# Router gating moved to the transposed side of the expert step, with retuned dealing of the row-max units

A Trainium2 kernel in raw Bass, reviewed for correctness before it was run.

## The reference

~~~python
import numpy as np
import jax
import jax.numpy as jnp
def _softmax(x, axis=-1):
    return jax.nn.softmax(x, axis=axis)
def _gelu(x):
    return jax.nn.gelu(x, approximate=True)
def _silu(x):
    return jax.nn.silu(x)
def _sigmoid(x):
    return jax.nn.sigmoid(x)
def _layernorm(x, axis=-1, eps=1e-05):
    m = jnp.mean(x, axis=axis, keepdims=True)
    v = jnp.var(x, axis=axis, keepdims=True)
    return (x - m) / jnp.sqrt(v + eps)
def _scatter_add(tgt, idx, src, axis=0):
    return tgt.at[idx].add(src)
def _segment_sum(src, seg, n):
    return jax.ops.segment_sum(src, seg, n)
kernel_name = 'mk_seq_preln_d1_jaxref_r8_043018'
def setup_inputs(seed: int=0):
    np.random.seed(seed)
    _w = jnp.asarray
    def _L0_attn_setup():
        import jax, jax.numpy as jnp
        import numpy as np
        import math
        B, L, D, H = (32, 64, 512, 32)
        HD = D // H
        key = jax.random.key(seed)
        ks = jax.random.split(key, 9)
        s = 1.0 / math.sqrt(D)
        return {'x': jax.random.normal(ks[0], (B, L, D), jnp.float32), 'Wq': jax.random.normal(ks[1], (D, D), jnp.float32) * s, 'bq': jax.random.normal(ks[2], (D,), jnp.float32) * s, 'Wk': jax.random.normal(ks[3], (D, D), jnp.float32) * s, 'bk': jax.random.normal(ks[4], (D,), jnp.float32) * s, 'Wv': jax.random.normal(ks[5], (D, D), jnp.float32) * s, 'bv': jax.random.normal(ks[6], (D,), jnp.float32) * s, 'Wo': jax.random.normal(ks[7], (D, D), jnp.float32) * s, 'bo': jax.random.normal(ks[8], (D,), jnp.float32) * s}
    _L0_attn_in = _L0_attn_setup()
    def _L0_ffn_setup():
        import jax, jax.numpy as jnp
        import numpy as np
        B_, S, D = (4, 512, 512)
        E, R, O = (8, 16, 512)
        TOP_K = 2
        SCALING = 8.0 / R
        key = jax.random.key(seed)
        ks = jax.random.split(key, 5)
        x = jax.random.normal(ks[0], (B_, S, D), dtype=jnp.float32)
        router_w = jax.random.normal(ks[1], (E, D), dtype=jnp.float32) * (1.0 / np.sqrt(D))
        router_b = jax.random.normal(ks[2], (E,), dtype=jnp.float32) * 0.01
        A = jax.random.normal(ks[3], (E, R, D), dtype=jnp.float32) * (1.0 / np.sqrt(D))
        Bm = jax.random.normal(ks[4], (E, O, R), dtype=jnp.float32) * 0.02
        return {'x': x, 'router_w': router_w, 'router_b': router_b, 'A': A, 'Bm': Bm}
    _L0_ffn_in = _L0_ffn_setup()
    _d = {'L0_attn_x': _L0_attn_in['x'], 'L0_attn_Wq': _L0_attn_in['Wq'], 'L0_attn_bq': _L0_attn_in['bq'], 'L0_attn_Wk': _L0_attn_in['Wk'], 'L0_attn_bk': _L0_attn_in['bk'], 'L0_attn_Wv': _L0_attn_in['Wv'], 'L0_attn_bv': _L0_attn_in['bv'], 'L0_attn_Wo': _L0_attn_in['Wo'], 'L0_attn_bo': _L0_attn_in['bo'], 'L0_ffn_router_w': _L0_ffn_in['router_w'], 'L0_ffn_router_b': _L0_ffn_in['router_b'], 'L0_ffn_A': _L0_ffn_in['A'], 'L0_ffn_Bm': _L0_ffn_in['Bm']}
    _x0 = _d['L0_attn_x']
    _d['L0_attn_x'] = jax.random.normal(jax.random.fold_in(jax.random.key(seed), 1), (2, 1024, 512), dtype=_x0.dtype)
    del _x0
    return _d
def reference(L0_attn_x, L0_attn_Wq, L0_attn_bq, L0_attn_Wk, L0_attn_bk, L0_attn_Wv, L0_attn_bv, L0_attn_Wo, L0_attn_bo, L0_ffn_router_w, L0_ffn_router_b, L0_ffn_A, L0_ffn_Bm):
    def _L0_attn_ref(x, Wq, bq, Wk, bk, Wv, bv, Wo, bo):
        import jax, jax.numpy as jnp
        import numpy as np
        import math
        B, L, D, H = (32, 64, 512, 32)
        HD = D // H
        b, l, d = x.shape
        h, hd = (H, HD)
        q = (x @ Wq.T + bq).reshape(b, l, h, hd).transpose(0, 2, 1, 3)
        k = (x @ Wk.T + bk).reshape(b, l, h, hd).transpose(0, 2, 1, 3)
        v = (x @ Wv.T + bv).reshape(b, l, h, hd).transpose(0, 2, 1, 3)
        scores = jnp.einsum('bhqd,bhkd->bhqk', q, k) / math.sqrt(hd)
        causal = jnp.tril(jnp.ones((l, l), bool))
        scores = jnp.where(causal, scores, -jnp.inf)
        att = jax.nn.softmax(scores, axis=-1)
        out = jnp.einsum('bhqk,bhkd->bhqd', att, v)
        out = out.transpose(0, 2, 1, 3).reshape(b, l, d)
        return out @ Wo.T + bo
    def _L0_ffn_ref(x, router_w, router_b, A, Bm):
        import jax, jax.numpy as jnp
        import numpy as np
        B_, S, D = (4, 512, 512)
        E, R, O = (8, 16, 512)
        TOP_K = 2
        SCALING = 8.0 / R
        flat = x.reshape(-1, x.shape[-1])
        N = flat.shape[0]
        logits = flat @ router_w.T + router_b
        probs = jax.nn.softmax(logits, axis=-1)
        topv, topi = jax.lax.top_k(probs, TOP_K)
        gates = topv / jnp.sum(topv, axis=-1, keepdims=True)
        w = jnp.zeros((N, E), dtype=flat.dtype).at[jnp.arange(N)[:, None], topi].add(gates)
        h = jnp.einsum('nd,erd->ner', flat, A)
        hw = h * w[:, :, None]
        out = jnp.einsum('ner,eor->no', hw, Bm) * SCALING
        return out.reshape(*x.shape[:-1], O)
    x = L0_attn_x
    x = x + _L0_attn_ref(_layernorm(x, axis=-1), L0_attn_Wq, L0_attn_bq, L0_attn_Wk, L0_attn_bk, L0_attn_Wv, L0_attn_bv, L0_attn_Wo, L0_attn_bo)
    x = x + _L0_ffn_ref(_layernorm(x, axis=-1), L0_ffn_router_w, L0_ffn_router_b, L0_ffn_A, L0_ffn_Bm)
    return x
_drawn_inputs = setup_inputs
def setup_inputs(seed=0):
    import zlib
    import numpy as np
    out = dict(_drawn_inputs(seed))
    spreads = {}
    factors = {'L0_attn_bq': 8.0, 'L0_attn_bk': 8.0, 'L0_ffn_router_b': 8.0}
    for name, (base, spread) in spreads.items():
        noise = np.random.default_rng([zlib.crc32(name.encode()), seed]).standard_normal(out[name].shape)
        drawn = base * np.exp(spread * noise) if base else spread * noise
        out[name] = jnp.asarray(drawn.astype(out[name].dtype))
    for name, factor in factors.items():
        out[name] = (out[name] * factor).astype(out[name].dtype)
    return out
~~~

## The kernel before

This version passed the check below.

Parts that the change does not touch are left out, as marked.

~~~python
from contextlib import ExitStack
import concourse.bass as bass
from concourse import mybir
ALU = mybir.AluOpType
ACT = mybir.ActivationFunctionType
AX = mybir.AxisListType
F32 = mybir.dt.float32
BF16 = mybir.dt.bfloat16
P = 128
BATCH, L, D = 2, 1024, 512
H, HD = 32, 16
E, R, TOP = 8, 16, 2
ER = E * R
LORA_SCALE = 8.0 / R
EPS = 1e-5
Q_SCALE = HD ** -0.5
TT = L // P
KC = D // P
HG = 4
NG = H // HG
CH = 512
NCH = L // CH
TPC = CH // P
SLOT = P // HG
NEG = -1e30
LOW = -3e38
PARTS = 3
Q_PART = (0, 0, 0, 1, 1, 2)
K_PART = (0, 1, 2, 0, 1, 0)
TERMS = HD * len(Q_PART)
MROWS = 2
STEPS = [(c, kb, CH - P * max(0, kb - TPC * c)) for c in range(NCH) for kb in range(TPC * (c + 1))]
NS = len(STEPS)
DIAG = [kb >= TPC * c for c, kb, _ in STEPS]
ND = sum(DIAG)
LAST = [max(s for s in range(NS) if STEPS[s][0] == c) for c in range(NCH)]
UNITS = []
for _i in (0, 7, 1, 6, 2, 5, 3, 4):
    for _j in range(HG):
        for _c in range(_i // TPC):
            UNITS.append((_i, _j, _c * CH, CH, False))
        UNITS.append((_i, _j, (_i // TPC) * CH, P * (_i % TPC + 1), True))
NU = len(UNITS)
DIAG_UNITS = [v for v in range(NU) if UNITS[v][4]]
PV_LAG = 2
NSPLIT = 2 * KC * NCH
STACK_DMAS = 2 * len(Q_PART)
BODY = 3
LOOPS = (NG - 2) // BODY
UNIT_STEPS = 9
EARLY = 9
def cut(units, steps):
    step_cost = [STEPS[s][2] + P for s in steps]
    unit_cost = [UNITS[v][3] + P for v in units]
    dealt, v = {}, 0
    for x, s in enumerate(steps):
        start = v
        while v < len(units) and sum(unit_cost[:v + 1]) * sum(step_cost) <= sum(unit_cost) * sum(step_cost[:x + 1]):
            v += 1
        dealt[s] = units[start:v]
    assert v == len(units)
    return dealt
DEALT = {**cut(range(EARLY, NU), range(UNIT_STEPS)), **cut(range(EARLY), range(UNIT_STEPS, NS))}
def units_of(s):
    return [("unit" if s < UNIT_STEPS else "early", v) for v in DEALT[s]]
LAST_UNIT_STEP = UNIT_STEPS - 1
OT_PREV_STEP, OT_STEP, MT_STEP = PV_LAG, LAST[0] + PV_LAG + 1, LAST_UNIT_STEP + 1
RING = 3
MT_PLACE = 3
def step_items(s):
    items = units_of(s)
    return items[:MT_PLACE] + ["max rows"] + items[MT_PLACE:] if s == MT_STEP else items
RING_ITEMS = [x for s in range(NS) for x in step_items(s)]
SUMS_BEFORE = {step_items(s + 1)[-1]: s + 1 for s in (OT_PREV_STEP, OT_STEP)}
HEAD_ITEMS = NU + 1 + EARLY
GROUP_ITEMS = len(RING_ITEMS)
RING_ROW = HEAD_ITEMS + (NG - 1) * GROUP_ITEMS
# ... lines 78 to 82 left out
def pair_items(first):
    items = []
    for s in range(NS):
        items += [("scores", s, 0), ("scores", s, 1)]
        if s == OT_PREV_STEP and not first:
            items.append("out of the group before")
        if s == OT_STEP:
            items.append("out")
    return items
PAIR_GROUP = 2 * NS + NCH
PAIR_ROW = NG * PAIR_GROUP
assert PAIR_GROUP % 2 == 0
def pair_base(g, first):
    return 0 if first else g * PAIR_GROUP - 1
def pair_slot(k, first):
    return (pair_base(1, first) + k) % 2
def unit_places(first):
    if first:
        places = {v: v - EARLY for v in range(EARLY)}
    else:
        places = {v: RING_ITEMS.index(("early", v)) - GROUP_ITEMS for v in range(EARLY)}
    places.update({x[1]: k for k, x in enumerate(RING_ITEMS) if x[0] == "unit"})
    return places
ROUTER_OPS = 22
RT_EXP = 3
PB = 3
XR = 4
JUNK = 2
PROJ_BANK, PROJ_BANKS = 2, 4
ST_BANK = 2
NPROJ = NSPLIT + TT
LAPS = [len(range(r, NG, BODY)) for r in range(BODY)]
POOL_CONSTS = 9
VEC_CONSTS = 3 + E
FIRST_MAX, LAST_MAX = NSPLIT // KC + 5, NPROJ - 4
def head_items(u):
    if FIRST_MAX <= u <= LAST_MAX:
        n, k = LAST_MAX + 1 - FIRST_MAX, u - FIRST_MAX
        return [("unit", v) for v in range(NU * k // n, NU * (k + 1) // n)]
    if u == LAST_MAX + 1:
        return ["max rows"]
    n, k = NPROJ - 2 - LAST_MAX, u - LAST_MAX - 2
    return [("early", v) for v in range(EARLY * k // n, EARLY * (k + 1) // n)] if k >= 0 else []
def split_unit(u):
    return u // (2 * NCH), u % 2, u // 2 % NCH
# ... lines 128 to 131 left out
def block_kernel(nc, x, wq, bq, wk, bk, wv, bv, wo, bo, rw, rb, la, lb, out):
    parts = nc.dram_tensor("qk_parts", [BATCH, 2, PARTS, D, L], BF16).ap()
    with ExitStack() as ctx:
        def sb(name, shape, dt=F32):
            return ctx.enter_context(nc.sbuf_tensor(name, shape, dt))
        def sem(name):
            return ctx.enter_context(nc.semaphore(name))
        ident = sb("ident", [P, P])
        ident_b = sb("ident_b", [P, P], BF16)
        strip = sb("strip", [P, CH])
        w_sb = {n: sb(f"w{n}_sb", [P, KC, D]) for n in "qkvo"}
        la_sb = sb("la_sb", [P, KC, ER + E])
        lb_sb = sb("lb_sb", [P, D])
        bias_qk = sb("bias_qk", [P, 2, KC])
# ... lines 146 to 161 left out
        split = sb("split", [P, 2, PARTS, CH], BF16)
        v_sb = sb("v_sb", [P, TT, D])
        x2 = v_sb
        vg = sb("vg", [P, BODY, TT, HG, SLOT])
        qs = sb("qs", [P, BODY, HG, L], BF16)
        ks = sb("ks", [P, BODY, HG, L], BF16)
        mx = sb("mx", [P, BODY, NCH, HG * TT])
        mf = sb("mf", [P, HG * TT])
        mb = sb("mb", [P, P], BF16)
        mt = sb("mt", [P, P], BF16)
        junk = sb("junk", [P, JUNK, CH], BF16)
        pt = sb("pt", [P, PB, HG, CH])
        oT = sb("oT", [P, NCH, CH])
        rden = sb("rden", [P, NCH, HG * TPC])
        turned = sb("turned", [P, NCH, CH])
        attT = sb("attT", [P, 2, KC, P])
        x2T = att[:, :, :].rearrange("p t (k c) -> p t k c", k=KC)
        pt_flat = pt[:, :, :, :].rearrange("p a b c -> p (a b c)")
        hw = pt_flat[:, 0:TT * ER].rearrange("p (t n) -> p t n", t=TT)
        hwT = sb("hwT", [P, 2, TPC, P])
        rt = sb("rt", [P, 7, TT, E])
        rs = sb("rs", [P, 8, TT])
        banks = ctx.enter_context(nc.psum_tensor("banks", [P, 8, CH], F32))
        O_BANK = 6
        LOGIT_BANK, H_BANK = 6, 2
        RING_BANKS = (0, 1, 7)
        s_w = {n: sem(f"w_{n}_loaded") for n in "qkvo"}
        s_w0 = {n: sem(f"w_{n}_first_tile_loaded") for n in "qk"}
        s_small = sem("small_loaded")
        s_x = [sem(f"x_loaded{i}") for i in range(XR)]
        s_parts = [sem(f"parts_written{k}") for k in range(4)]
        s_stack = [sem(f"stack_loaded{i}") for i in range(BODY)]
        s_mrow = sem("max_rows_loaded")
        s_y = sem("y_stored")
        s_pool = sem("pool_consts")
        s_vec = sem("vector_consts")
        s_bias = sem("biases_loaded")
# ... lines 199 to 216 left out
        s_mf = sem("row_max")
        s_m1 = sem("row_max_part1")
        s_mb = sem("row_max_parts")
        s_pair = sem("pair_filled")
        s_pair_free = sem("pair_emptied")
        s_mask = sem("probs_masked")
        s_vg = sem("v_group_copied")
        s_pv = sem("pv_done")
        s_ot = sem("out_T_copied")
        s_rd = sem("denominators_inverted")
        s_on = sem("out_normalised")
        s_aT = sem("att_transposed")
        s_aTc = sem("att_T_copied")
        s_xb = sem("x_plus_bias")
        s_wo = sem("att_projected")
        s_x2 = sem("x2_ready")
        s_lg = sem("router_logits")
        s_h = sem("experts_down")
        s_rt = sem("router_step")
        s_re = sem("router_exp")
        s_hw = sem("h_gated")
        s_hT = sem("hw_transposed")
        s_hTc = sem("hw_T_copied")
        s_up = sem("experts_up")
        s_out = sem("y_ready")
        SMALL = 16 * 6
        def group_loop(eng, b, group):
            group(b * NG, 0, 0, True, False)
            with eng.Fori(0, LOOPS) as k:
                for q in range(BODY):
                    g = k * BODY + (1 + q)
                    group(b * NG + g, g, (1 + q) % BODY, False, False)
            group(b * NG + (NG - 1), NG - 1, (NG - 1) % BODY, False, True)
        block = ctx.enter_context(nc.Block())
        @block.sync
        def _(sp):
            def load_weight(n, w):
                sp.dma_start(w_sb[n][:, :, :], w.rearrange("(k p) n -> p k n", p=P)).then_inc(s_w[n], 16)
            w_view = {n: w.rearrange("(k p) n -> p k n", p=P) for n, w in zip("qk", (wq, wk))}
            sp.wait_ge(s_x[1], 16)
            for n in "qk":
# ... lines 258 to 261 left out
            for row, src in ((bv_row, bv), (bo_row, bo), (rb_row, rb)):
                n = src.shape[0]
                sp.dma_start(row[:, :], src.rearrange("(a n) -> a n", a=1).to_broadcast([P, n])).then_inc(s_small, 16)
            sp.dma_start(la_sb[:, :, 0:ER], la.rearrange("(k p) n -> p k n", p=P)).then_inc(s_small, 16)
            sp.dma_start(la_sb[:, :, ER:ER + E], rw.rearrange("(k p) n -> p k n", p=P)).then_inc(s_small, 16)
            sp.dma_start(lb_sb[:, :], lb).then_inc(s_small, 16)
            load_weight("v", wv)
            load_weight("o", wo)
            sp.wait_ge(s_vec, VEC_CONSTS)
            for i in range(BODY):
                first = 1 if i == 0 else 0
                sp.dma_start(ks[TERMS:TERMS + MROWS, i, first:HG, :],
                               ks[TERMS:TERMS + MROWS, 0, 0, :].unsqueeze(1).to_broadcast([MROWS, HG - first, L])
                               ).then_inc(s_neg, 16)
            with sp.Fori(0, BATCH) as b:
# ... lines 277 to 284 left out
                def load_block(g, r, k):
                    w, n = k // len(Q_PART), k % len(Q_PART)
                    dst, part = ((qs, Q_PART[n]), (ks, K_PART[n]))[w]
                    src = parts_b[0, w, part, bass.ds(g * (HG * HD), HG * HD), :]
# ... lines 289 to 331 left out
        def _(pool):
            pool.memset(ident[:, :], 0.0).then_inc(s_pool, 1)
            pool.memset(ident_b[:, :], 0.0).then_inc(s_pool, 1)
            pool.memset(strip[:, :], 0.0).then_inc(s_pool, 1)
# ... lines 336 to 345 left out
            with pool.Fori(0, BATCH) as b:
# ... lines 347 to 359 left out
                def normalise(n, g, c, k):
# ... lines 361 to 365 left out
                    pool.tensor_tensor(out=dst.rearrange("p t (j d) -> p t j d", j=HG), in0=src[:, :, :, 0:HD],
                                       in1=inverse.unsqueeze(3).to_broadcast([P, TPC, HG, HD]),
                                       op=ALU.mult).then_inc(s_on, 1)
                def group(n, g, r, first, last):
                    items, base = pair_items(first), pair_base(g, first)
                    for s in range(NS):
# ... lines 372 to 375 left out
                        if DIAG[s]:
                            pool.wait_ge(s_pair_free, b * PAIR_ROW + base + items.index(("scores", s, 1)) + 1)
                            pool.nop(nofuse=True)
                            blk = pt[:, s % PB, :, 0:P]
# ... lines 380 to 394 left out
        def _(act):
            act.dma_start(bias_qk[:, 0, :], bq).then_inc(s_bias, 16)
            act.dma_start(bias_qk[:, 1, :], bk).then_inc(s_bias, 16)
            act.wait_ge(s_bias, 2 * 16)
            act.activation(bias_q[:, :], bias_qk[:, 0, :], ACT.Copy, scale=Q_SCALE).then_inc(s_bias_q, 1)
            act.wait_ge(s_bias_q, 1)
            with act.Fori(0, BATCH) as b:
                def copy_transposed(i):
                    act.wait_ge(s_xT, b * (2 * TT) + (i + 1))
                    act.activation(xhT[:, :, i * P:(i + 1) * P], banks[:, i % 2, :].rearrange("p (k c) -> p k c", k=KC),
                                   ACT.Copy).then_inc(s_xTc, 1)
                x_b = x[bass.ds(b, 1)]
                def load_x(i):
# ... lines 408 to 416 left out
                for u in range(NSPLIT):
# ... lines 418 to 421 left out
                    if u >= 2:
                        act.wait_ge(s_q3, b * NSPLIT + (u - 1))
                        act.wait_ge(s_parts[(u - 2) % 4], b * (16 * NSPLIT // 4) + 16 * ((u - 2) // 4 + 1))
                    src = banks[:, PROJ_BANK + u % PROJ_BANKS, :]
                    bias, scale = (bias_q[:, t:t + 1], Q_SCALE) if w == 0 else (bias_qk[:, 1, t:t + 1], 1.0)
                    act.activation(qf[:, u % 2, :], src, ACT.Identity, bias=bias,
# ... lines 428 to 430 left out
                def copy_out(n, c):
                    act.wait_ge(s_pv, n * NS + (LAST[c] + 1))
                    act.activation(oT[:, c, :], banks[:, O_BANK, :], ACT.Copy).then_inc(s_ot, 1)
                def copy_turned(n, c, k, slot):
                    act.wait_ge(s_pair, b * PAIR_ROW + k + 1)
                    act.activation(turned[:, c, :], banks[:, ST_BANK + 2 * slot, :], ACT.Copy).then_inc(s_pair_free, 1)
                def group(n, g, r, first, last):
                    items, base = pair_items(first), pair_base(g, first)
                    for s, (c, kb, w) in enumerate(STEPS):
                        for hp in range(2):
                            k = items.index(("scores", s, hp))
                            bank = ST_BANK + 2 * pair_slot(k, first)
                            act.wait_ge(s_pair, b * PAIR_ROW + base + k + 1)
                            if not (first and s < PB):
                                act.wait_ge(s_pv, n * NS + (s - PB + 1))
                            act.activation(pt[:, s % PB, 2 * hp:2 * hp + 2, 0:w],
                                           banks[:, bank:bank + 2, 0:w], ACT.Exp).then_inc(s_pair_free, 1)
                            if hp == 0 and s == PV_LAG - 1 and not first:
                                copy_out(n - 1, 1)
                            if hp == 0 and s == LAST[0] + PV_LAG:
                                copy_out(n, 0)
                        if s == OT_PREV_STEP and not first:
                            k = items.index("out of the group before")
                            act.wait_ge(s_on, n * NCH - 1)
                            copy_turned(n - 1, 1, base + k, pair_slot(k, first))
                        if s == OT_STEP:
                            k = items.index("out")
                            if not first:
                                act.wait_ge(s_on, n * NCH - 1)
                            copy_turned(n, 0, base + k, pair_slot(k, first))
                group_loop(act, b, group)
                copy_out(b * NG + (NG - 1), 1)
                act.wait_ge(s_on, b * (NG * NCH) + (NG * NCH - 2))
                copy_turned(b * NG + (NG - 1), 1, PAIR_ROW - 1, (PAIR_ROW - 1) % 2)
                for i in range(TT + 3):
                    if i < TT:
                        act.wait_ge(s_aT, b * TT + (i + 1))
                        if i >= 2:
                            act.wait_ge(s_wo, b * TT + (i - 1))
                        act.activation(attT[:, i % 2, :, :], banks[:, i % 2, :].rearrange("p (k c) -> p k c", k=KC),
                                       ACT.Copy).then_inc(s_aTc, 1)
                    if 0 <= i - 3 < TT:
                        a = i - 3
                        act.wait_ge(s_xT, b * (2 * TT) + (TT + a + 1))
                        act.activation(x2T[:, a, :, :], banks[:, 4 + a % 2, :].rearrange("p (k c) -> p k c", k=KC),
                                       ACT.Copy).then_inc(s_xTc, 1)
                act.wait_ge(s_rt, b * ROUTER_OPS + RT_EXP)
                act.activation(rt[:, 2, :, :], rt[:, 1, :, :], ACT.Exp).then_inc(s_re, 1)
                for q in range(TT // TPC):
                    act.wait_ge(s_hT, b * (TT // TPC) + (q + 1))
                    act.activation(hwT[:, q, :, :], banks[:, q, :].rearrange("p (t c) -> p t c", t=TPC),
                                   ACT.Copy).then_inc(s_hTc, 1)
                act.wait_ge(s_x2, b * TT + TT)
        @block.vector
        def _(dve):
            dve.memset(mx[:, :, :, :], LOW).then_inc(s_vec, 1)
            dve.memset(mb[:, :], 0.0).then_inc(s_vec, 1)
            dve.memset(ks[TERMS:TERMS + MROWS, 0, 0, :], -1.0).then_inc(s_vec, 1)
            for e in range(E):
                dve.memset(rank[:, :, e:e + 1], float(E - e)).then_inc(s_vec, 1)
            dve.nop(nofuse=True).then_inc(s_y, 1)
            dve.wait_ge(s_vec, VEC_CONSTS)
            dve.wait_ge(s_pool, POOL_CONSTS)
            with dve.Fori(0, BATCH) as b:
                def moments(src, m):
                    k = m % 2
                    dve.bn_stats(ln_stat[:, k, :], src).then_inc(s_stat, 1)
                    dve.wait_ge(s_stat, b * (2 * TT) + (m + 1))
                    dve.nop(nofuse=True)
                    dve.bn_aggr(ln_mv[:, k, :], ln_stat[:, k, :]).then_inc(s_aggr, 1)
                    dve.wait_ge(s_aggr, b * (2 * TT) + (m + 1))
                    dve.tensor_scalar(ln_var[:, k:k + 1], ln_mv[:, k, 1:2], EPS, None, ALU.add).then_inc(s_var, 1)
                def normed(src, i, m):
# ... lines 504 to 507 left out
                    dve.tensor_scalar(xh[:, k, :], src, ln_mv[:, k, 0:1], ln_rstd[:, k:k + 1],
                                      ALU.subtract, ALU.mult).then_inc(s_xh, 1)
                for i in range(TT + 1):
                    if i < TT:
# ... lines 512 to 517 left out
                def unit_max(rr, v, base, at, slot):
                    i, j, k0, w, diag = UNITS[v]
                    dst = mx[:, rr, k0 // CH, j * TT + i:j * TT + i + 1]
                    bank = banks[:, RING_BANKS[slot(at[v])], :]
                    filled(base + at[v])
                    if diag:
# ... lines 524 to 543 left out
                def copy_max_rows(k, slot):
                    filled(k)
                    dve.tensor_copy(mt[0:MROWS * HG * TT, :],
                                    banks[0:MROWS * HG * TT, RING_BANKS[slot], :].bitcast(BF16)[:, 0:P]).then_inc(s_emptied, 1)
                def invert_sums(n, c, k):
                    dve.wait_ge(s_pair_free, b * PAIR_ROW + k + 1)
# ... lines 550 to 566 left out
                def copy_v(i):
                    def add_bias():
# ... lines 569 to 571 left out
                        dve.wait_ge(s_proj, b * NPROJ + (NSPLIT + i + 1))
                        dve.tensor_tensor(out=v_sb[:, i, :], in0=banks[:, PROJ_BANK + (NSPLIT + i) % PROJ_BANKS, :],
                                          in1=bv_row[:, :], op=ALU.add).then_inc(s_v, 1)
                    return [add_bias]
                own = {v: v for v in range(NU)}
                for u in range(NPROJ + 1):
# ... lines 578 to 583 left out
                    for k in range(max(len(jobs), len(items))):
                        if k < len(jobs):
                            jobs[k]()
                        if k >= len(items):
                            continue
                        if items[k] == "max rows":
                            copy_max_rows(NU, NU % RING)
                        elif items[k][0] == "unit":
                            unit_max(0, items[k][1], 0, own, lambda at: at % RING)
                            if items[k][1] == NU - 1:
                                for operation in max_parts(b * NG, 0, 0, own):
                                    operation()
                        else:
                            unit_max(1, items[k][1], NU + 1, own, lambda at: (NU + 1 + at) % RING)
                def group(n, g, r, first, last):
                    pairs, pbase = pair_items(first), pair_base(g, first)
# ... lines 600 to 630 left out
                for i in range(TT + 1):
                    if i < TT:
                        dve.wait_ge(s_wo, b * TT + (i + 1))
                        dve.wait_ge(s_xb, b * TT + (i + 1))
                        dve.tensor_tensor(out=x2[:, i, :], in0=banks[:, 2 + i % 2, :], in1=x_in[:, i % XR, :],
                                          op=ALU.add).then_inc(s_x2, 1)
                        dve.wait_ge(s_x2, b * TT + (i + 1))
# ... lines 638 to 641 left out
                def link(ins):
                    steps[0] += 1
                    ins.then_inc(s_rt, 1)
                    dve.wait_ge(s_rt, b * ROUTER_OPS + steps[0])
                def over_experts(x):
                    return x.unsqueeze(2).to_broadcast([P, TT, E])
                def each(out, a, b_, op):
                    link(dve.tensor_tensor(out=out, in0=a, in1=b_, op=op))
                def row(n):
                    return rs[:, n, :]
                logits, shifted, expd, probs, tmp, first_hot, second_hot = (rt[:, n, :, :] for n in range(7))
                big, z, rz, p1, f1, p2, f2, rg = (row(n) for n in range(8))
                dve.wait_ge(s_lg, b * TT + TT)
                each(logits, banks[:, LOGIT_BANK, 0:TT * E].rearrange("p (t e) -> p t e", t=TT), rb_row[:, :].unsqueeze(1).to_broadcast([P, TT, E]), ALU.add)
                link(dve.tensor_reduce(big, logits, AX.X, ALU.max))
                each(shifted, logits, over_experts(big), ALU.subtract)
                assert steps[0] == RT_EXP
                dve.wait_ge(s_re, b + 1)
                link(dve.tensor_reduce(z, expd, AX.X, ALU.add))
                link(dve.reciprocal(rz, z))
                each(probs, expd, over_experts(rz), ALU.mult)
                def take_best(src, best, mark, hot):
                    link(dve.tensor_reduce(best, src, AX.X, ALU.max))
                    each(tmp, src, over_experts(best), ALU.is_equal)
                    each(tmp, tmp, rank[:, :, :], ALU.mult)
                    link(dve.tensor_reduce(mark, tmp, AX.X, ALU.max))
                    each(hot, tmp, over_experts(mark), ALU.is_equal)
                take_best(probs, p1, f1, first_hot)
                link(dve.scalar_tensor_tensor(out=shifted, in0=first_hot, scalar=-2.0, in1=probs, op0=ALU.mult, op1=ALU.add))
                take_best(shifted, p2, f2, second_hot)
                each(rg, p1, p2, ALU.add)
                link(dve.reciprocal(rg, rg))
                each(tmp, first_hot, second_hot, ALU.add)
                link(dve.scalar_tensor_tensor(out=tmp, in0=tmp, scalar=LORA_SCALE, in1=probs, op0=ALU.mult, op1=ALU.mult))
                each(logits, tmp, over_experts(rg), ALU.mult)
                assert steps[0] == ROUTER_OPS, steps
                for q in range(TT // TPC):
                    dve.wait_ge(s_h, b * (TT // TPC) + (q + 1))
                    tiles = slice(q * TPC, (q + 1) * TPC)
                    dve.tensor_tensor(out=hw[:, tiles, :].rearrange("p t (e r) -> p t e r", e=E),
                                      in0=banks[:, H_BANK + q, :].rearrange("p (t e r) -> p t e r", t=TPC, e=E),
                                      in1=logits[:, tiles, :].unsqueeze(3).to_broadcast([P, TPC, E, R]),
                                      op=ALU.mult).then_inc(s_hw, 1)
                for i in range(TT):
                    dve.wait_ge(s_up, b * TT + (i + 1))
                    dve.tensor_tensor(out=x2[:, i, :], in0=banks[:, 2 + i % 4, :], in1=x2[:, i, :],
                                      op=ALU.add).then_inc(s_out, 1)
        @block.tensor
        def _(pe):
            pe.wait_ge(s_pool, POOL_CONSTS)
            with pe.Fori(0, BATCH) as b:
                def transpose_tile(bank, src, s):
                    for k in range(KC):
                        m = pe.transpose(banks[:, bank, k * P:(k + 1) * P], src[:, k * P:(k + 1) * P], ident[:, :])
                    m.then_inc(s, 1)
                def transpose_normed(i):
                    pe.wait_ge(s_xh, b * (2 * TT) + (i + 1))
                    if i >= 2:
                        pe.wait_ge(s_xTc, b * (2 * TT) + (i - 1))
                    transpose_tile(i % 2, xh[:, i % 2, :], s_xT)
                def bank_free(u):
# ... lines 703 to 707 left out
                def project(u, between):
                    for i in tiles_before(u):
                        transpose_normed(i)
                    bank_free(u)
                    bank = banks[:, PROJ_BANK + u % PROJ_BANKS, :]
                    if u < NSPLIT:
                        t, w, c = split_unit(u)
# ... lines 715 to 723 left out
                    for k in range(KC):
# ... lines 725 to 731 left out
                        if k == KC - 1:
                            m.then_inc(s_proj, 1)
                        for x in between[len(between) * k // KC:len(between) * (k + 1) // KC]:
                            if x == "max rows":
                                turn_max(b * NG, NU, NU % RING)
# ... lines 737 to 742 left out
                def unit_scores(r, v, k, slot, fresh=False):
                    i, j, k0, w, diag = UNITS[v]
                    if not fresh:
                        emptied(k)
                    pe.matmul(banks[:, RING_BANKS[slot], 0:w], qs[0:TERMS, r, j, i * P:(i + 1) * P],
                              ks[0:TERMS, r, j, k0:k0 + w], start=True, stop=True).then_inc(s_filled, 1)
                def pair_free(k):
                    pe.wait_ge(s_pair_free, b * PAIR_ROW + k - 1)
                def scores_T(r, s, hp, g, first):
# ... lines 752 to 758 left out
                    for j in range(2 * hp, 2 * hp + 2):
                        m = pe.matmul(banks[:, bank + j % 2, 0:w], ks[0:TERMS + MROWS, r, j, kb * P:(kb + 1) * P],
                                      qs[0:TERMS + MROWS, r, j, (c + 1) * CH - w:(c + 1) * CH], start=True, stop=True)
                    m.then_inc(s_pair, 1)
                def pv(n, r, s, exps, first):
# ... lines 764 to 773 left out
                    for j in range(HG):
                        m = pe.matmul(banks[j * SLOT:(j + 1) * SLOT, O_BANK, CH - w:CH], vg[:, r, kb, j, :],
                                      pt[:, s % PB, j, 0:w], start=(kb == 0), stop=(s == LAST[c]))
                    m.then_inc(s_pv, 1)
                def exps_before(s):
                    before = pair_items(False)
                    return before.index(("scores", s, 1)) + 1 - len(before)
                def turn_out(n, c, k, slot):
                    pe.wait_ge(s_ot, n * NCH + (c + 1))
                    pair_free(k)
                    for t in range(TPC):
                        m = pe.transpose(banks[:, ST_BANK + 2 * slot, t * P:(t + 1) * P], oT[:, c, t * P:(t + 1) * P],
                                         ident[:, :])
                    m.then_inc(s_pair, 1)
                def turn_max(n, k, slot):
                    pe.wait_ge(s_mb, n + 1)
                    emptied(k)
                    pe.transpose(banks[:, RING_BANKS[slot], :].bitcast(BF16)[:, 0:P], mb[:, :],
                                 ident_b[:, :]).then_inc(s_filled, 1)
                def stack_ready(g, r):
                    q = (r + 2) % BODY
                    fill = 16 * STACK_DMAS
                    if r == 0 and LAPS[q] == 2:
                        fills = fill if isinstance(g, int) else 2 * fill
                    else:
                        fills = g * (fill // BODY) + (2 - q + BODY) * (fill // BODY)
                    pe.wait_ge(s_stack[q], b * (fill * LAPS[q]) + fills)
                for u in range(NPROJ):
                    if u == FIRST_MAX:
                        pe.wait_ge(s_stack[0], b * (16 * STACK_DMAS * LAPS[0]) + 16 * STACK_DMAS)
                    if u == LAST_MAX + 2:
                        pe.wait_ge(s_stack[1], b * (16 * STACK_DMAS * LAPS[1]) + 16 * STACK_DMAS)
                    project(u, head_items(u))
                pe.wait_ge(s_v, b * TT + (TT - 2))
                pe.wait_ge(s_neg, 16 * BODY)
                def group(n, g, r, first, last):
                    pe.wait_ge(s_mrow, n * (16 * MROWS) + 16 * MROWS)
                    pairs, base = pair_items(first), pair_base(g, first)
                    for s in range(NS):
                        items = [] if last else step_items(s)
                        n_ = len(items); cuts = [0, (2 * n_ + 2) // 5, (3 * n_ + 2) // 5, n_, n_]
                        def some_items(a, z):
                            for x in items[cuts[a]:cuts[z]]:
                                k = RING_ITEMS.index(x)
                                if x == "max rows":
                                    turn_max(n + 1, ring_base(g) + k, ring_slot(r, k))
                                else:
                                    ahead = 1 if x[0] == "unit" else 2
                                    unit_scores((r + ahead) % BODY, x[1], ring_base(g) + k, ring_slot(r, k))
                        scores_T(r, s, 0, g, first)
                        if s == UNIT_STEPS and not last:
                            stack_ready(g, r)
                        some_items(0, 1)
                        if s >= PV_LAG:
                            pv(n, r, s - PV_LAG, base + pairs.index(("scores", s - PV_LAG, 1)) + 1, first)
                        elif not first:
                            t = NS + s - PV_LAG
                            pv(n - 1, (r - 1) % BODY, t, base + exps_before(t), False)
                        some_items(1, 2)
# ... lines 833 to 845 left out
                for i in range(TT + 4):
# ... lines 847 to 857 left out
                    if 0 <= i - 1 < TT:
# ... lines 859 to 862 left out
                        for k in range(KC):
                            m = pe.matmul(banks[:, 2 + a % 2, :], attT[:, a % 2, k, :], w_sb["o"][:, k, :],
                                          start=(k == 0), stop=(k == KC - 1))
                        m.then_inc(s_wo, 1)
                    if 0 <= i - 3 < TT:
                        a = i - 3
                        pe.wait_ge(s_xh, b * (2 * TT) + (TT + a + 1))
                        if a >= 2:
                            pe.wait_ge(s_xTc, b * (2 * TT) + (TT + a - 1))
                        transpose_tile(4 + a % 2, xh[:, a % 2, :], s_xT)
                    if 0 <= i - 4 < TT:
                        a = i - 4
                        pe.wait_ge(s_xTc, b * (2 * TT) + (TT + a + 1))
                        for k in range(KC):
                            m = pe.matmul(banks[:, LOGIT_BANK, a * E:(a + 1) * E], x2T[:, a, k, :],
                                          la_sb[:, k, ER:ER + E], start=(k == 0), stop=(k == KC - 1))
                        m.then_inc(s_lg, 1)
                for q in range(TT // TPC):
                    pe.wait_ge(s_x2, b * TT + (TT - 1 + q))
                    for t in range(TPC):
                        for k in range(KC):
                            m = pe.matmul(banks[:, H_BANK + q, t * ER:(t + 1) * ER], x2T[:, q * TPC + t, k, :],
                                          la_sb[:, k, 0:ER], start=(k == 0), stop=(k == KC - 1))
                    m.then_inc(s_h, 1)
                for q in range(TT // TPC):
                    pe.wait_ge(s_hw, b * (TT // TPC) + (q + 1))
                    for t in range(TPC):
                        m = pe.transpose(banks[:, q, t * P:(t + 1) * P], hw[:, q * TPC + t, :], ident[:, :])
                    m.then_inc(s_hT, 1)
                for i in range(TT):
                    if i % TPC == 0:
                        pe.wait_ge(s_hTc, b * (TT // TPC) + (i // TPC + 1))
                    if i >= 4:
                        pe.wait_ge(s_out, b * TT + (i - 3))
                    pe.matmul(banks[:, 2 + i % 4, :], hwT[:, i // TPC, i % TPC, :], lb_sb[:, :],
                              start=True, stop=True).then_inc(s_up, 1)
def kernel(**inputs):
    import numpy as _np
    import concourse.bacc as _bacc
    from concourse import mybir as _mybir
    from concourse.bass_utils import run_bass_kernel_spmd as _run
    f = {n: _np.asarray(a) for n, a in inputs.items()}
    data = {
        "x": f["L0_attn_x"],
        "wq": f["L0_attn_Wq"].T, "bq": f["L0_attn_bq"].reshape(KC, P).T,
        "wk": f["L0_attn_Wk"].T, "bk": f["L0_attn_bk"].reshape(KC, P).T,
        "wv": f["L0_attn_Wv"].T, "bv": f["L0_attn_bv"],
        "wo": f["L0_attn_Wo"].T, "bo": f["L0_attn_bo"],
        "rw": f["L0_ffn_router_w"].T, "rb": f["L0_ffn_router_b"],
        "la": f["L0_ffn_A"].reshape(ER, D).T,
        "lb": f["L0_ffn_Bm"].transpose(0, 2, 1).reshape(ER, D),
    }
    nc = _bacc.Bacc("TRN2", target_bir_lowering=False, num_devices=1)
    arrays, args = {}, []
    for name, a in data.items():
        a = _np.ascontiguousarray(a)
        arrays[f"in_{name}"] = a
        args.append(nc.dram_tensor(f"in_{name}", a.shape, _mybir.dt.from_np(a.dtype), kind="ExternalInput").ap())
    args.append(nc.dram_tensor("out_x", f["L0_attn_x"].shape, F32, kind="ExternalOutput").ap())
# ... lines 922 to 925 left out
~~~

## The change

The expert tail should lose most of its serial work. The down-projection is now computed already transposed, as four 512-column matmuls per half of the tokens, and ScalarE copies it to `hwT` while VectorE still works on the router. VectorE then expands the gates to `gx`, TensorE transposes them, and one multiply per half gates `hwT` in place before the up-projection. Two more units of the row-max pass are dealt early (`EARLY = 11`), and each step's units are cut into four even slices.

~~~diff
--- before.py
+++ after.py
@@ -47,9 +47,9 @@
 STACK_DMAS = 2 * len(Q_PART)
 BODY = 3
 LOOPS = (NG - 2) // BODY
 UNIT_STEPS = 9
-EARLY = 9
+EARLY = 11
 def cut(units, steps):
     step_cost = [STEPS[s][2] + P for s in steps]
     unit_cost = [UNITS[v][3] + P for v in units]
     dealt, v = {}, 0
@@ -102,9 +102,9 @@
     else:
         places = {v: RING_ITEMS.index(("early", v)) - GROUP_ITEMS for v in range(EARLY)}
     places.update({x[1]: k for k, x in enumerate(RING_ITEMS) if x[0] == "unit"})
     return places
-ROUTER_OPS = 22
+ROUTER_OPS = 21
 RT_EXP = 3
 PB = 3
 XR = 4
 JUNK = 2
@@ -176,9 +176,9 @@
         turned = sb("turned", [P, NCH, CH])
         attT = sb("attT", [P, 2, KC, P])
         x2T = att[:, :, :].rearrange("p t (k c) -> p t k c", k=KC)
         pt_flat = pt[:, :, :, :].rearrange("p a b c -> p (a b c)")
-        hw = pt_flat[:, 0:TT * ER].rearrange("p (t n) -> p t n", t=TT)
+        gx = pt_flat[:, 0:TT * ER].rearrange("p (t n) -> p t n", t=TT)
         hwT = sb("hwT", [P, 2, TPC, P])
         rt = sb("rt", [P, 7, TT, E])
         rs = sb("rs", [P, 8, TT])
         banks = ctx.enter_context(nc.psum_tensor("banks", [P, 8, CH], F32))
@@ -231,13 +231,14 @@
         s_wo = sem("att_projected")
         s_x2 = sem("x2_ready")
         s_lg = sem("router_logits")
         s_h = sem("experts_down")
+        s_hc = sem("h_T_copied")
         s_rt = sem("router_step")
         s_re = sem("router_exp")
-        s_hw = sem("h_gated")
-        s_hT = sem("hw_transposed")
-        s_hTc = sem("hw_T_copied")
+        s_gx = sem("gates_expanded")
+        s_gT = sem("gates_transposed")
+        s_hw = sem("h_T_gated")
         s_up = sem("experts_up")
         s_out = sem("y_ready")
         SMALL = 16 * 6
         def group_loop(eng, b, group):
@@ -476,11 +477,11 @@
                                        ACT.Copy).then_inc(s_xTc, 1)
                 act.wait_ge(s_rt, b * ROUTER_OPS + RT_EXP)
                 act.activation(rt[:, 2, :, :], rt[:, 1, :, :], ACT.Exp).then_inc(s_re, 1)
                 for q in range(TT // TPC):
-                    act.wait_ge(s_hT, b * (TT // TPC) + (q + 1))
-                    act.activation(hwT[:, q, :, :], banks[:, q, :].rearrange("p (t c) -> p t c", t=TPC),
-                                   ACT.Copy).then_inc(s_hTc, 1)
+                    act.wait_ge(s_h, b * (TT // TPC) + (q + 1))
+                    act.activation(hwT[:, q, :, :], banks[:, H_BANK + q, :].rearrange("p (t c) -> p t c", t=TPC),
+                                   ACT.Copy).then_inc(s_hc, 1)
                 act.wait_ge(s_x2, b * TT + TT)
         @block.vector
         def _(dve):
             dve.memset(mx[:, :, :, :], LOW).then_inc(s_vec, 1)
@@ -672,17 +673,20 @@
                 each(rg, p1, p2, ALU.add)
                 link(dve.reciprocal(rg, rg))
                 each(tmp, first_hot, second_hot, ALU.add)
                 link(dve.scalar_tensor_tensor(out=tmp, in0=tmp, scalar=LORA_SCALE, in1=probs, op0=ALU.mult, op1=ALU.mult))
-                each(logits, tmp, over_experts(rg), ALU.mult)
                 assert steps[0] == ROUTER_OPS, steps
                 for q in range(TT // TPC):
-                    dve.wait_ge(s_h, b * (TT // TPC) + (q + 1))
                     tiles = slice(q * TPC, (q + 1) * TPC)
-                    dve.tensor_tensor(out=hw[:, tiles, :].rearrange("p t (e r) -> p t e r", e=E),
-                                      in0=banks[:, H_BANK + q, :].rearrange("p (t e r) -> p t e r", t=TPC, e=E),
-                                      in1=logits[:, tiles, :].unsqueeze(3).to_broadcast([P, TPC, E, R]),
-                                      op=ALU.mult).then_inc(s_hw, 1)
+                    dve.tensor_tensor(out=gx[:, tiles, :].rearrange("p t (e r) -> p t e r", e=E),
+                                      in0=tmp[:, tiles, :].unsqueeze(3).to_broadcast([P, TPC, E, R]),
+                                      in1=rg[:, tiles].unsqueeze(2).unsqueeze(3).to_broadcast([P, TPC, E, R]),
+                                      op=ALU.mult).then_inc(s_gx, 1)
+                for q in range(TT // TPC):
+                    dve.wait_ge(s_gT, b * (TT // TPC) + (q + 1))
+                    dve.wait_ge(s_hc, b * (TT // TPC) + (q + 1))
+                    dve.tensor_tensor(out=hwT[:, q, :, :], in0=banks[:, q, :].rearrange("p (t c) -> p t c", t=TPC),
+                                      in1=hwT[:, q, :, :], op=ALU.mult).then_inc(s_hw, 1)
                 for i in range(TT):
                     dve.wait_ge(s_up, b * TT + (i + 1))
                     dve.tensor_tensor(out=x2[:, i, :], in0=banks[:, 2 + i % 4, :], in1=x2[:, i, :],
                                       op=ALU.add).then_inc(s_out, 1)
@@ -810,9 +814,9 @@
                     pe.wait_ge(s_mrow, n * (16 * MROWS) + 16 * MROWS)
                     pairs, base = pair_items(first), pair_base(g, first)
                     for s in range(NS):
                         items = [] if last else step_items(s)
-                        n_ = len(items); cuts = [0, (2 * n_ + 2) // 5, (3 * n_ + 2) // 5, n_, n_]
+                        cuts = [len(items) * x // 4 for x in range(5)]
                         def some_items(a, z):
                             for x in items[cuts[a]:cuts[z]]:
                                 k = RING_ITEMS.index(x)
                                 if x == "max rows":
@@ -878,21 +882,20 @@
                                           la_sb[:, k, ER:ER + E], start=(k == 0), stop=(k == KC - 1))
                         m.then_inc(s_lg, 1)
                 for q in range(TT // TPC):
                     pe.wait_ge(s_x2, b * TT + (TT - 1 + q))
-                    for t in range(TPC):
-                        for k in range(KC):
-                            m = pe.matmul(banks[:, H_BANK + q, t * ER:(t + 1) * ER], x2T[:, q * TPC + t, k, :],
-                                          la_sb[:, k, 0:ER], start=(k == 0), stop=(k == KC - 1))
+                    for k in range(KC):
+                        m = pe.matmul(banks[:, H_BANK + q, :], la_sb[:, k, 0:ER], x2T[:, q * TPC:(q + 1) * TPC, k, :],
+                                      start=(k == 0), stop=(k == KC - 1))
                     m.then_inc(s_h, 1)
                 for q in range(TT // TPC):
-                    pe.wait_ge(s_hw, b * (TT // TPC) + (q + 1))
+                    pe.wait_ge(s_gx, b * (TT // TPC) + (q + 1))
                     for t in range(TPC):
-                        m = pe.transpose(banks[:, q, t * P:(t + 1) * P], hw[:, q * TPC + t, :], ident[:, :])
-                    m.then_inc(s_hT, 1)
+                        m = pe.transpose(banks[:, q, t * P:(t + 1) * P], gx[:, q * TPC + t, :], ident[:, :])
+                    m.then_inc(s_gT, 1)
                 for i in range(TT):
                     if i % TPC == 0:
-                        pe.wait_ge(s_hTc, b * (TT // TPC) + (i // TPC + 1))
+                        pe.wait_ge(s_hw, b * (TT // TPC) + (i // TPC + 1))
                     if i >= 4:
                         pe.wait_ge(s_out, b * TT + (i - 3))
                     pe.matmul(banks[:, 2 + i % 4, :], hwT[:, i // TPC, i % TPC, :], lb_sb[:, :],
                               start=True, stop=True).then_inc(s_up, 1)
~~~

## The check

The check is the build for the chip, then a run in the instruction-level simulator with its race detector on. The run must end, and the outputs must be finite and agree with the reference within bounds. The ways it can end:

A. it passes
B. a data race: two accesses to the same memory (SBUF, PSUM or DRAM) that nothing orders, a PSUM bank conflict among them
C. a semaphore race: a wait that different increments can meet, or an increment or clear that is not ordered with a wait and can change what the wait sees
D. deadlock or hang: instructions wait on each other for ever, whether the build finds the cycle, the simulator stops, or the run times out
E. NaN or inf turns up in an output or on the way
F. wrong values: finite, but they differ from the reference by more than the check allows
G. a read of memory that was never written or still holds another tile's data, or an access out of bounds
H. the build refuses the kernel: no space, an operand or instruction that the hardware rules do not allow, or a check of the builder such as low-precision accumulation
I. the chip stops the program with an error

## The review, before the run

**Banks 2 and 3, the riskiest reuse.** The down-projection fills `banks[:, H_BANK + q, :]`, which is bank 2 for q=0 and bank 3 for q=1. The reader is now ScalarE: `act.activation(hwT[:, q, :, :], banks[:, H_BANK + q, :]...)`, which increments `s_hc`. The up-projection then writes `banks[:, 2 + i % 4, :]`, so i=0 takes bank 2 and i=1 takes bank 3.

- In the old code VectorE read both banks. TensorE waited for `s_hw` of both halves before its transposes, so both reads were ordered before any up matmul.
- In the new code the transposes wait on `s_gx`, which says nothing about banks 2 and 3.
- At i=0 TensorE waits for `s_hw >= 2b+1`. That increment is VectorE's q=0 multiply, which waited for `s_hc >= 2b+1`, so only ScalarE's first copy is known to be done. Bank 2 is safe.
- At i=1 there is no wait: `i % TPC` is 1 and `i >= 4` is false. Bank 3 is overwritten with nothing requiring ScalarE's q=1 copy to have finished. `s_hc >= 2b+2` is awaited only by VectorE's q=1 multiply, and TensorE sees that only at i=4.

No other path closes this. ScalarE's q=1 copy follows its exp, so VectorE's `s_re` wait does not cover it. The final `s_x2` wait on ScalarE points the other way. The copy will usually be early, because many router operations lie between, but that is timing and not order. The Trainium skill's PSUM page treats different engines on one bank and quadrant as needing a semaphore.

**Banks 0 and 1.** The gate transposes overwrite the attention transposes, whose ScalarE copies precede the output projection. VectorE reads them before `s_hw`. TensorE has seen both halves by i=4, before the next batch reuses the banks. Safe.

**Banks 4 and 5.** ScalarE's `x2T` copies are awaited through `s_xTc` before the logits. Safe.

**Fill of banks 2 and 3.** `s_x2 >= b*TT + (TT-1+q)` covers VectorE's last read of each bank (i=6, i=7). Safe.

**`gx` in `pt`.** It no longer waits for `s_h`. The router waited for all `s_lg`, and TensorE issues the logits after every PV matmul. In the next batch ScalarE writes `pt` only after `s_pair`, behind the transposes in TensorE order. Safe.

**`hwT`.** ScalarE writes it, VectorE multiplies in place after `s_hc` and `s_gT`, and TensorE reads after `s_hw`. The next batch's ScalarE write follows `s_h`, behind the old up matmuls. Safe.

**Counts.** The router makes 3 links to `RT_EXP`, then 3, 5, 1, 5, 2, 1 and 1, which is 21. `s_h`, `s_hc`, `s_gx`, `s_gT` and `s_hw` each rise by 2 per batch, matching their waits.

**Ring.** NU is 48, HEAD_ITEMS is 60, GROUP_ITEMS is 49 and RING_ROW is 403. Three groups make 147 items, a multiple of 3, so slots still repeat per loop trip. Steps 0 to 8 get 5, 3, 3, 2, 4, 5, 4, 5, 6 units; steps 9 to 11 get 6, 3, 2 early ones. Steps 3 and 7 are not empty, so `SUMS_BEFORE` holds. Item order is unchanged by `cuts`. The hidden part of the group must call the fourth slice; the five-entry list in the old code suggests it does.

**Shapes and numerics.** `la_sb[:, k, 0:ER]` against `x2T[:, 4 tiles, k, :]` gives [128 er, 512 tokens], which matches the transposed gates and `hwT`. The 3-D moving operand against a 2-D output is a small build risk. The broadcasts of `tmp` and `rg` are sound, and the product has the same factors.

**Least trust:** the up matmul at i=1 into bank 3 against ScalarE's second copy of h. It passes only if the detector credits the q=0 wait with an increment that it did not require.

A 0.17, B 0.73, C 0.01, D 0.03, E 0.005, F 0.015, G 0.01, H 0.025, I 0.005

Forecast: B

## The result

The version failed with a data race.

~~~text
PsumBankConflict: PSUM bank conflict (core 0): PE WRITE(banks) and the earlier Activation READ(banks) both use PSUM bank 3, partitions 0-31, and nothing orders them: the earlier instruction is Activation instruction #294 and engine PE is only synchronized with Activation instructions through #293. Two engines may not access one 2048-byte PSUM bank within the same 32-partition quadrant at the same time, reads included and whether or not their bytes overlap (here partitions 0-127 on Activation and 0-127 on PE): the bank is one single-ported RAM per partition and the hardware does not arbitrate. On trn2 the NEFF runs to completion and NRT reports TRAINIUM_NC_ERROR_TYPE_PSUM_COLLISION (NRT_EXEC_COMPLETED_WITH_ERR, code 1004), a colliding read can return corrupted data and a colliding Activation or DVE write is mostly dropped; measured for every pairing of a PE write, an Activation read or write and a DVE read or write in one block, clean across quadrants and across banks. Order the two with a semaphore wait, or put them on different banks. (neuron-cc's scheduler fences such pairs, in a pass concourse does not run; Tile serializes the accesses to each PSUM bank.)
Prior Instruction I-2372 : ACT Activation wait:S[experts_down]>=R[Activation_tmp_2369] out=[dt.float32@hwT_set+512:[[1024, 128], [1, 512]]] in=[dt.float32@banks_set+1536:[[4096, 128], [1, 512]], 0, 1, 0] func=ActivationFunctionType.Copy  update:S[h_T_copied]++1
Current Instruction I-8799 :  PE Matmult out=[dt.float32@banks_set+1536:[[4096, 128], [1, 512]]] in=[dt.float32@lb_sb_set:[[512, 128], [1, 512]], dt.float32@hwT_set+128:[[1024, 128], [1, 128]]] start_tensor_calc=True stop_tensor_calc=True tile_size=(128, 128) tile_position=(0, 0)  update:S[experts_up]++1
~~~

## The repair

A later version passed the same check. Against the failing version:

~~~diff
--- before.py
+++ after.py
@@ -886,18 +886,19 @@
                     for k in range(KC):
                         m = pe.matmul(banks[:, H_BANK + q, :], la_sb[:, k, 0:ER], x2T[:, q * TPC:(q + 1) * TPC, k, :],
                                       start=(k == 0), stop=(k == KC - 1))
                     m.then_inc(s_h, 1)
                 for q in range(TT // TPC):
                     pe.wait_ge(s_gx, b * (TT // TPC) + (q + 1))
                     for t in range(TPC):
                         m = pe.transpose(banks[:, q, t * P:(t + 1) * P], gx[:, q * TPC + t, :], ident[:, :])
                     m.then_inc(s_gT, 1)
+                pe.wait_ge(s_hc, b * (TT // TPC) + TT // TPC)
                 for i in range(TT):
                     if i % TPC == 0:
                         pe.wait_ge(s_hw, b * (TT // TPC) + (i // TPC + 1))
                     if i >= 4:
                         pe.wait_ge(s_out, b * TT + (i - 3))
                     pe.matmul(banks[:, 2 + i % 4, :], hwT[:, i // TPC, i % TPC, :], lb_sb[:, :],
                               start=True, stop=True).then_inc(s_up, 1)
 def kernel(**inputs):
     import numpy as _np
~~~

## Why

**The fault.** Bank 3 changed reader in this version, and TensorE's wait before overwriting it did not follow.

The down-projection of half q fills `banks[:, H_BANK + q, :]`. With `H_BANK` equal to 2, the second half lands in bank 3. ScalarE now empties it with `act.activation(hwT[:, q, :, :], banks[:, H_BANK + q, :].rearrange(...), ACT.Copy)`, which increments `s_hc`. The up-projection writes `banks[:, 2 + i % 4, :]`, so i=1 writes bank 3.

**What TensorE knows at i=1.**
- The gate transposes waited for `s_gx`. VectorE raises it without waiting for this batch's `s_hc`, so it says nothing of ScalarE's copies of h in this batch.
- At i=0 TensorE waits for `s_hw` to reach `2b + 1`. That increment comes from VectorE's multiply of half 0, which waited for `s_hc` at `2b + 1`, so only the first copy is known to be done.
- At i=1 neither condition holds: `i % TPC` is 1, and `i >= 4` is false. TensorE issues the matmul with no further wait.
- The second copy, `s_hc` at `2b + 2`, is awaited only by VectorE's multiply of half 1. TensorE first waits for that multiply at i=4.

**The message agrees in every operand.** The earlier instruction waits on `experts_down`, reads `banks_set+1536` and writes `hwT_set+512`. Bank 3 starts at 3 × 512 = 1536, and half 1 of `hwT` starts at 4 × 128 = 512, so it is the q=1 copy. The later instruction writes `banks_set+1536`, reads `hwT_set+128` and updates `experts_up`, so it is the up matmul at i=1. TensorE is synchronised through Activation #293 and the copy is #294, which fits knowledge of the first copy only.

**Why the earlier version was ordered.** VectorE's gating multiplies read banks 2 and 3 there. TensorE waited for `s_hw` of each half before that half's transposes, hence for both before any up matmul. The change moved the read to ScalarE and moved TensorE's waits for `s_hw` into the up loop, where the one for the second half comes at i=4. Bank 2 is still covered by the half-0 wait; bank 3 is not.

**The repair.** The one added line is `pe.wait_ge(s_hc, b * (TT // TPC) + TT // TPC)` before the up loop. `TT // TPC` is 2, so it waits for `2b + 2`. `s_hc` rises by two per batch, so that value requires both of this batch's copies. Each increment is attached to the copy itself and so marks its completion. The wait makes the read of bank 3 finish before its overwrite, so it cures the race and does not merely silence the check.

It closes no cycle. The second copy needs `s_h`, which TensorE raises earlier in its own order, and the router's exp before it.

The rest of the change needed no repair. `EARLY = 11`, the new `cuts`, `ROUTER_OPS = 21`, the transposed matmuls and the in-place gating all remain in the version that passed.

**Not settled.** The message reports missing order. It gives no times, so the runs do not show whether the two accesses overlapped. Eighteen router operations come after the exp and before the gates are expanded, so the copy may usually finish early.

## On a chip

It could do harm if the two accesses met in time: the Trainium skill's PSUM page and the tool message both say that the hardware does not arbitrate between two engines on one bank and quadrant and raises a collision error (status 1004); the page adds that colliding readers mostly get wrong data. A matmul that ran before the copy would also leave up-projection values in `hwT` in place of the second half of h, as the code shows. How often either would happen on a chip is not shown; the router operations after the exp suggest that the copy has a head start.

## The review in hindsight

The review was right, and named both instructions that the tool later reported. The deciding step was to take the overwritten banks one iteration at a time and ask what TensorE's last wait requires: "At i=1 there is no wait: `i % TPC` is 1 and `i >= 4` is false."

It then looked for another path. It ruled out `s_gx`, `s_re` and the final `s_x2` wait, and traced `s_hc >= 2b+2` to a multiply that TensorE first awaits at i=4. It also kept apart the likely timing ("The copy will usually be early") from order, which is what the detector judges.

The places it called safe, such as `gx` in `pt`, banks 0 and 1, the counts and the ring, agree with the repaired version passing with all of them unchanged.

## What to carry to other kernels

When a change moves the read of a PSUM bank to another engine, go to the next writer of that bank and check that its waits cover the new reader; a wait that covered the old reader may now cover only part. Where one wait serves several iterations and each writes a different bank, check each iteration against the exact increment that the wait requires. A long head start is not order: the detector here judged what the waits guarantee, and the Trainium skill's PSUM page asks for a semaphore by bank and quadrant.
